# A change to a kernel

A Trainium2 kernel in Tile for eight cores. Each change is traced through the code before it is run; then its result is given, and at the end why.

## The inputs

From the reference program:

~~~python
kernel_name = 'mk_xattn_ffn_d1_seqx_r8_43a415'
~~~

The reference program's inputs, by name, type and shape, before any split over the cores:

~~~text
x: bfloat16 [128, 64, 128]
ctx_1024: bfloat16 [128, 64, 128]
L0_xattn_Wq: bfloat16 [128, 128]
L0_xattn_bq: bfloat16 [128]
L0_xattn_Wk: bfloat16 [128, 128]
L0_xattn_bk: bfloat16 [128]
L0_xattn_Wv: bfloat16 [128, 128]
L0_xattn_bv: bfloat16 [128]
L0_xattn_Wo: bfloat16 [128, 128]
L0_xattn_bo: bfloat16 [128]
L0_ffn_Wr: bfloat16 [8, 128]
L0_ffn_br: bfloat16 [8]
L0_ffn_W1: bfloat16 [8, 512, 128]
L0_ffn_b1: bfloat16 [8, 512]
L0_ffn_W2: bfloat16 [8, 128, 512]
L0_ffn_b2: bfloat16 [8, 128]
~~~

## The kernel

This version passes the check below.

~~~python
from contextlib import ExitStack
from concourse import bass, mybir
from concourse.masks import make_identity
BF = mybir.dt.bfloat16
F16 = mybir.dt.float16
F32 = mybir.dt.float32
I32 = mybir.dt.int32
ALU = mybir.AluOpType
ACTF = mybir.ActivationFunctionType
AX = mybir.AxisListType
R8 = ("core_a", "core_b", "hbm")
SHIFT = 0.0625
SCALE = float(8 ** -0.5)
NORM_LIMIT = 224.0
FORCE_SLOW = False
def input_shard_spec():
    return {
        "x": (R8, None, None),
        "ctx_1024": (R8, None, None),
        "L0_ffn_W1": (R8, None, None),
        "L0_ffn_b1": (R8, None),
        "L0_ffn_W2": (R8, None, None),
    }
def kernel(tc, ins, outs):
    nc = tc.nc
    V, S, G, P = nc.vector, nc.scalar, nc.gpsimd, nc.tensor
    groups = [list(range(8))]
    with ExitStack() as st:
        const = st.enter_context(tc.tile_pool(name="const", bufs=1))
        work = st.enter_context(tc.tile_pool(name="work", bufs=2))
        ps_s = st.enter_context(tc.tile_pool(name="ps_s", bufs=4, space=bass.MemoryType.PSUM))
        ps_a = st.enter_context(tc.tile_pool(name="ps_a", bufs=2, space=bass.MemoryType.PSUM))
        ps_g = st.enter_context(tc.tile_pool(name="ps_g", bufs=2, space=bass.MemoryType.PSUM))
        def pg(dt=F32, n=512):
            return ps_g.tile([128, n], dt, name="pg", tag="pg")
        def ps1():
            return ps_s.tile([128, 512], F32, name="ps", tag="ps")
        def pa(dt=F32, n=512):
            return ps_a.tile([128, n], dt, name="pa", tag="pa")
        def after(*insts):
            hold = ExitStack()
            for i in insts:
                hold.enter_context(tc.issue_after(i.ins))
            return hold
        S.preload_act_table_set("natural_log_exp_and_others")
        X = const.tile([128, 2, 4, 128], BF, name="X")
        C = const.tile([128, 2, 4, 128], BF, name="C")
        xv = ins["x"][:, :, :].rearrange("b s d -> (b s) d").rearrange("(g b p s) d -> g p b (s d)", g=2, b=2, s=2)
        cv = ins["ctx_1024"][:, :, :].rearrange("b s d -> (b s) d").rearrange("(g b p s) d -> g p b (s d)", g=2, b=2, s=2)
        Wn = const.tile([128, 4, 128], BF, name="Wn")
        W1n = const.tile([128, 4, 128], BF, name="W1n")
        W2n = const.tile([128, 512], BF, name="W2n")
        Wrn = const.tile([8, 128], BF, name="Wrn")
        bq_h = const.tile([128, 1], BF, name="bq_h")
        bv_r = const.tile([128, 128], BF, name="bv_r")
        bo_r = const.tile([128, 128], BF, name="bo_r")
        br_r = const.tile([128, 8], BF, name="br_r")
        b1_r = const.tile([128, 512], BF, name="b1_r")
        b2_r = const.tile([128, 1024], BF, name="b2_r")
        def pair(t, g):
            return t[:, g].rearrange("p (b s) d -> p b (s d)", b=2)
        def every_row(ap, n):
            return ap.unsqueeze(0).to_broadcast([128, n])
        nc.sync.dma_start(out=pair(X, 0), in_=xv[0])
        nc.scalar.dma_start(out=Wn[:, 1], in_=ins["L0_xattn_Wk"][:, :])
        nc.sync.dma_start(out=pair(C, 0), in_=cv[0])
        nc.scalar.dma_start(out=Wn[:, 0], in_=ins["L0_xattn_Wq"][:, :])
        nc.sync.dma_start(out=Wn[:, 2], in_=ins["L0_xattn_Wv"][:, :])
        nc.sync.dma_start(out=bq_h[:], in_=ins["L0_xattn_bq"][:].unsqueeze(1))
        nc.sync.dma_start(out=pair(C, 1), in_=cv[1])
        nc.sync.dma_start(out=pair(X, 1), in_=xv[1])
        nc.sync.dma_start(out=bv_r[:], in_=every_row(ins["L0_xattn_bv"][:], 128))
        nc.sync.dma_start(out=W1n[:], in_=ins["L0_ffn_W1"][0].rearrange("(b f) d -> f b d", f=128))
        nc.sync.dma_start(out=b1_r[:], in_=ins["L0_ffn_b1"][0:1, :].to_broadcast([128, 512]))
        nc.sync.dma_start(out=W2n[:], in_=ins["L0_ffn_W2"][0])
        nc.sync.dma_start(out=Wn[:, 3], in_=ins["L0_xattn_Wo"][:, :])
        nc.sync.dma_start(out=bo_r[:], in_=every_row(ins["L0_xattn_bo"][:], 128))
        nc.sync.dma_start(out=Wrn[:], in_=ins["L0_ffn_Wr"][:, :])
        nc.sync.dma_start(out=br_r[:], in_=every_row(ins["L0_ffn_br"][:], 8))
        nc.sync.dma_start(out=b2_r[:], in_=every_row(ins["L0_ffn_b2"][:, :].rearrange("e d -> (e d)"), 1024))
        ident = const.tile([128, 128], BF, name="ident")
        make_identity(nc, ident[:])
        eps = const.tile([128, 1], F32, name="eps")
        G.memset(eps[:], 1e-5)
        m16 = const.tile([128, 16], F32, name="m16")
        G.memset(m16[:], 1.0)
        G.affine_select(out=m16[:], in_=m16[:], pattern=[[-8, 16]], compare_op=ALU.is_ge, fill=0.0, base=0, channel_multiplier=1)
        G.affine_select(out=m16[:], in_=m16[:], pattern=[[8, 16]], compare_op=ALU.is_ge, fill=0.0, base=7, channel_multiplier=-1)
        m8 = const.tile([128, 8], F32, name="m8")
        G.tensor_tensor(out=m8[:], in0=m16[:, 0:8], in1=m16[:, 8:16], op=ALU.add)
        bq_c = const.tile([128, 1], F32, name="bq_c")
        G.tensor_copy(out=bq_c[:], in_=bq_h[:])
        VaM = const.tile([128, 2, 2112], BF, name="VaM")
        G.memset(VaM[:, 0].bitcast(F32), 0.0)
        hm = const.tile([128, 576], BF, name="hm")
        V.memset(hm[:].bitcast(F32), 0.0)
        def diag(t, b, n):
            a = 8 + 16 * b
            return t[64 * b:64 * b + 64, a:a + 32 * n].rearrange("p (h x) -> p h x", x=32)[:, :, 0:8]
        def window(t, h):
            a = 32 * h + 8 - 8 * (h % 2)
            return t[:, a:a + 32]
        for b in range(2):
            V.memset(diag(hm, b, 16), 1.0)
        ones = const.tile([128, 128], BF, name="ones")
        cap = const.tile([128, 128], BF, name="cap")
        tri = const.tile([128, 128], BF, name="tri")
        ident8 = const.tile([128, 128], BF, name="ident8")
        cen = const.tile([128, 128], BF, name="cen")
        WoP = const.tile([128, 4, 128], BF, name="WoP")
        e128 = const.tile([128, 8], F32, name="e128")
        e128h = const.tile([128, 8], BF, name="e128h")
        d8 = const.tile([128, 8], F32, name="d8")
        iota = const.tile([128, 1024], F16, name="iota")
        pcol = const.tile([128, 8], F32, name="pcol")
        idf16 = const.tile([128, 128], F16, name="idf16")
        idf32 = const.tile([128, 128], F32, name="idf32")
        m16b = const.tile([128, 16], BF, name="m16b")
        wst = const.tile([4, 2], F32, name="wst")
        def late_constants():
            G.memset(ones[:], 1.0)
            G.memset(cap[:], NORM_LIMIT / 128.0)
            G.affine_select(out=tri[:], in_=ones[:], pattern=[[1, 128]], compare_op=ALU.is_ge, fill=0.0, base=-1, channel_multiplier=-1)
            G.tensor_scalar(out=ident8[:], in0=ident[:], scalar1=1.0 / (128.0 * SHIFT), scalar2=None, op0=ALU.mult)
            G.tensor_scalar(out=cen[:], in0=ident[:], scalar1=-1.0 / 128.0, scalar2=None, op0=ALU.add)
            G.memset(WoP[:].bitcast(F32), 0.0)
            G.memset(VaM[:, 1].bitcast(F32), 0.0)
            G.iota(e128[:], pattern=[[128, 8]], base=0, channel_multiplier=0, allow_small_or_imprecise_dtypes=True)
            G.tensor_copy(out=e128h[:], in_=e128[:])
            G.iota(d8[:], pattern=[[-1, 8]], base=8, channel_multiplier=0, allow_small_or_imprecise_dtypes=True)
            G.iota(iota[:], pattern=[[1, 1024]], base=0, channel_multiplier=0, allow_small_or_imprecise_dtypes=True)
            G.iota(pcol[:], pattern=[[128, 8]], base=0, channel_multiplier=1, allow_small_or_imprecise_dtypes=True)
            G.tensor_copy(out=idf16[:], in_=ident[:])
            G.tensor_copy(out=idf32[:], in_=ident[:])
            G.tensor_copy(out=m16b[:], in_=m16[:])
            G.memset(wst[:], 1.0)
            G.memset(smax[:], 0.0)
            G.affine_select(out=wst[:, 0:1], in_=wst[:, 0:1], pattern=[[0, 1]], compare_op=ALU.is_ge, fill=0.0, base=1, channel_multiplier=-1)
            G.affine_select(out=wst[:, 1:2], in_=wst[:, 1:2], pattern=[[0, 1]], compare_op=ALU.is_ge, fill=0.0, base=-2, channel_multiplier=1)
        QT = const.tile([128, 2, 512], BF, name="QT")
        QM = const.tile([128, 2, 8, 512], BF, name="QM")
        KT = const.tile([128, 2, 512], BF, name="KT")
        OT = const.tile([128, 2, 2, 256], BF, name="OT")
        WT = const.tile([128, 3, 128], BF, name="WT")
        WoZ = const.tile([128, 4, 128], BF, name="WoZ")
        WrT = const.tile([128, 8], BF, name="WrT")
        Wmine = const.tile([128, 1024], BF, name="Wmine")
        Wall = const.tile([128, 8, 1024], BF, name="Wall")
        smax = const.tile([128, 2, 4], F32, name="smax")
        def rstd_of(mv, name):
            r = work.tile([128, 4], F32, name=name)
            S.activation(out=r[:], in_=mv[:, :, 1], func=ACTF.Ln, bias=eps[:])
            last = S.activation(out=r[:], in_=r[:], func=ACTF.Exp, scale=-0.5)
            return r, last
        def stats_of(src, name):
            st6 = work.tile([128, 4, 6], F32, name=name + "6")
            mv = work.tile([128, 4, 2], F32, name=name)
            for j in range(4):
                V.bn_stats(out=st6[:, j], in_=src(j))
            for j in range(4):
                V.bn_aggr(out=mv[:, j], in_=st6[:, j])
            return mv
        zero = const.tile([128, 512], BF, name="zero")
        def spin(n):
            ps = ps1()
            for _ in range(n):
                P.matmul(out=ps[:], lhsT=zero[:, 0:128], rhs=zero[:], start=True, stop=True)
        V.memset(zero[:].bitcast(F32), 0.0)
        def weights_a():
            pw = pg(BF)
            for i in (1, 0, 2):
                P.transpose(out=pw[:, i * 128:(i + 1) * 128], in_=Wn[:, i], identity=ident[:])
            return pw
        def weights_a2(pw):
            V.tensor_copy(out=WT[:].rearrange("p a b -> p (a b)"), in_=pw[:, 0:384])
        def perm(ap):
            return ap.rearrange("d (x w p) -> d w x p", x=4, w=4)
        def split(ap):
            return ap.rearrange("d (w x p) -> d w x p", x=4, w=4)
        def kproj_a(g):
            pc = pg(BF)
            for j in range(4):
                P.transpose(out=pc[:, j * 128:(j + 1) * 128], in_=C[:, g, j], identity=ident[:])
            return pc
        def kproj_c(g, pc):
            cT = work.tile([128, 512], BF, name="cT")
            (V.tensor_copy if g else S.copy)(out=split(cT[:]), in_=perm(pc[:]))
            return cT
        def kproj_b(g, cT):
            pk = pg()
            P.matmul(out=pk[:], lhsT=WT[:, 1], rhs=cT[:], start=True, stop=True)
            (V.tensor_copy if g else S.copy)(out=KT[:, g], in_=pk[:])
        def vproj(g, cT):
            pv = pg()
            P.matmul(out=pv[:].rearrange("p (a b) -> p a b", a=4), lhsT=ident[:], rhs=bv_r[:].unsqueeze(1).to_broadcast([128, 4, 128]), start=True, stop=False)
            for w in range(4):
                P.matmul(out=pv[:, w * 128:(w + 1) * 128], lhsT=cT[:, w * 128:(w + 1) * 128], rhs=WT[:, 2], start=False, stop=(w == 3))
            for b in range(2):
                (V.tensor_copy if b else S.copy)(out=diag(VaM[:, g], b, 64), in_=pv[64 * b:64 * b + 64].rearrange("p (h d) -> p h d", d=8))
        def qproj_a(g):
            mv = stats_of(lambda j: X[:, g, j], "mv1")
            r, last = rstd_of(mv, "r1")
            return mv, r, last
        def qproj_b(g, mv, r):
            xn = work.tile([128, 4, 128], BF, name="xn")
            for j in range(4):
                V.tensor_scalar(out=xn[:, j], in0=X[:, g, j], scalar1=mv[:, j, 0:1], scalar2=r[:, j:j + 1], op0=ALU.subtract, op1=ALU.mult)
            px = pg(BF)
            for j in range(4):
                P.transpose(out=px[:, j * 128:(j + 1) * 128], in_=xn[:, j], identity=ident[:])
            xT = work.tile([128, 512], BF, name="xT")
            xcopy = V.tensor_copy(out=split(xT[:]), in_=perm(px[:]))
            return xT, xcopy
        def qproj_c(g, xT):
            pq = pg()
            P.matmul(out=pq[:], lhsT=WT[:, 0], rhs=xT[:], start=True, stop=True)
            qcopy = S.activation(out=QT[:, g], in_=pq[:], func=ACTF.Identity, bias=bq_c[:])
            return qcopy
        def qmask(g):
            last = {}
            for s in range(8):
                if s in (2, 6):
                    last["G"] = G.tensor_scalar(out=QM[:, g, s], in0=QT[:, g], scalar1=m8[:, s:s + 1], scalar2=1.0, op0=ALU.mult, op1=ALU.mult)
                elif s == 4:
                    last["S"] = S.mul(out=QM[:, g, s], in_=QT[:, g], mul=m8[:, s:s + 1])
                else:
                    last["V"] = V.tensor_scalar(out=QM[:, g, s], in0=QT[:, g], scalar1=m8[:, s:s + 1], scalar2=None, op0=ALU.mult)
            return list(last.values())
        sqs = {}
        def guard_squares(g):
            sq = work.tile([128, 2, 512], BF, name="sq")
            G.tensor_tensor(out=sq[:, 0], in0=QT[:, g], in1=QT[:, g], op=ALU.mult)
            G.tensor_tensor(out=sq[:, 1], in0=KT[:, g], in1=KT[:, g], op=ALU.mult)
            sqs[g] = sq
        def guard_stats(g):
            sq = sqs[g]
            pn = pg(F32, 128)
            for a in range(2):
                for j in range(4):
                    P.matmul(out=pn[:, (a * 4 + j) * 16:(a * 4 + j + 1) * 16], lhsT=sq[:, a, j * 128:(j + 1) * 128], rhs=m16b[:], start=True, stop=True)
            V.tensor_reduce(out=smax[:, g, 0:2], in_=pn[:].rearrange("p (a b) -> p a b", a=2), axis=AX.X, op=ALU.max)
        def attn(g, slow=False):
            if slow:
                for s in range(8):
                    V.tensor_scalar(out=QM[:, g, s], in0=KT[:, g], scalar1=m8[:, s:s + 1], scalar2=None, op0=ALU.mult)
            kv = KT[:, g].rearrange("d (i k) -> d i k", i=8)
            qn = QT[:, g].rearrange("d (i k) -> d i k", i=8)
            qv = QM[:, g].rearrange("d s (i q) -> d s i q", i=8)
            pav = [pa(), pa()]
            Es = work.tile([128, 4, 16, 64], BF, name="E", bufs=2)
            def scores(w):
                ps = [ps1(), ps1()]
                for b in range(2):
                    for hf in range(2):
                        rs = slice(64 * hf, 64 * hf + 64)
                        P.matmul(out=ps[hf][64 * b:64 * b + 64], lhsT=(qn if slow else kv)[rs, 2 * w + b], rhs=qv[rs, :, 2 * w + b], start=True, stop=True)
                return ps
            def probs(w, ps):
                E = Es[:, w]
                if not slow:
                    for hf in range(2):
                        S.activation(out=E[:, 8 * hf:8 * hf + 8].rearrange("p h q -> p (h q)"), in_=ps[hf][:], func=ACTF.Exp, scale=SCALE)
                    return
                mx = work.tile([128, 16], F32, name="smx")
                D = work.tile([128, 16, 64], F32, name="D", bufs=1)
                for hf in range(2):
                    hs = slice(8 * hf, 8 * hf + 8)
                    ps3 = ps[hf][:].rearrange("p (s k) -> p s k", k=64)
                    V.tensor_reduce(out=mx[:, hs], in_=ps3, axis=AX.X, op=ALU.max)
                    V.tensor_tensor(out=D[:, hs], in0=ps3, in1=mx[:, hs].unsqueeze(2).to_broadcast([128, 8, 64]), op=ALU.subtract)
                En = work.tile([128, 16, 64], BF, name="En", bufs=1)
                S.activation(out=En[:], in_=D[:], func=ACTF.Exp, scale=SCALE)
                for b in range(2):
                    pt = pg(BF, 1024)
                    bs = slice(64 * b, 64 * b + 64)
                    for h in range(16):
                        P.transpose(out=pt[bs, h * 64:(h + 1) * 64], in_=En[bs, h], identity=ident[bs, bs])
                    V.tensor_copy(out=E[bs].rearrange("p h q -> p (h q)"), in_=pt[bs])
            pend = [scores(0), scores(1)]
            yield
            for w in range(4):
                probs(w, pend.pop(0))
                if w < 2:
                    pend.append(scores(w + 2))
                for x in range(2):
                    for h2 in range(2):
                        for c in range(4):
                            h = 8 * x + 2 * c + h2
                            P.matmul(out=pav[x][32 * c:32 * c + 32, w * 64:(w + 1) * 64], lhsT=window(VaM[:, g, w * 512:], h), rhs=Es[:, w, h], start=(w == 0 and h2 == 0), stop=False)
                if w % 2:
                    u = w // 2
                    for x in range(2):
                        for h2 in range(2):
                            for c in range(4):
                                h = 8 * x + 2 * c + h2
                                P.matmul(out=pav[x][32 * c:32 * c + 32, 256 + u * 128:256 + (u + 1) * 128].rearrange("p (r q) -> p r q", r=2), lhsT=window(hm[:], h), rhs=Es[:, 2 * u:2 * u + 2, h], start=False, stop=(u == 1 and h2 == 1))
                yield
            for x in range(2):
                rec = work.tile([128, 256], F32, name="rec")
                S.activation(out=rec[:], in_=pav[x][:, 256:512], func=ACTF.Ln)
                S.activation(out=rec[:], in_=rec[:], func=ACTF.Exp, scale=-1.0)
                V.tensor_tensor(
                    out=OT[:, g, x].rearrange("d (s w p) -> d w s p", s=2, w=4),
                    in0=pav[x][:, 0:256].rearrange("d (w s p) -> d w s p", s=2, w=4),
                    in1=rec[:].rearrange("d (w s p) -> d w s p", s=2, w=4),
                    op=ALU.mult,
                )
        def x1_matmuls(pz, g, tiles, last):
            n = len(tiles)
            a, b = tiles[0], tiles[-1] + 1
            P.matmul(out=pz[:], lhsT=ident[:], rhs=X[:, g, a:b].rearrange("p j d -> p (j d)"), start=True, stop=False)
            P.matmul(out=pz[:].rearrange("p (a b) -> p a b", a=n), lhsT=ident[:], rhs=bo_r[:].unsqueeze(1).to_broadcast([128, n, 128]), start=False, stop=False)
            for x in range(2):
                for j in tiles:
                    P.matmul(out=pz[:, (j - a) * 128:(j - a + 1) * 128], lhsT=OT[:, g, x, (j % 2) * 128:(j % 2 + 1) * 128], rhs=WoZ[:, 2 * x + j // 2], start=False, stop=(last and x == 1 and j == b - 1))
        def x1_halves(g):
            halves = [pa(F32, 256), pa(F32, 256)]
            for c in range(2):
                x1_matmuls(halves[c], g, [2 * c, 2 * c + 1], False)
            return halves
        def route(g):
            pz = pg()
            x1_matmuls(pz, g, [0, 1, 2, 3], True)
            mv = stats_of(lambda j: pz[:, j * 128:(j + 1) * 128], "mv2")
            r, _ = rstd_of(mv, "r2")
            xn = work.tile([128, 4, 128], BF, name="xn2")
            px = pg(BF)
            for j in range(4):
                V.tensor_scalar(out=xn[:, j], in0=pz[:, j * 128:(j + 1) * 128], scalar1=mv[:, j, 0:1], scalar2=r[:, j:j + 1], op0=ALU.subtract, op1=ALU.mult)
            for j in range(4):
                P.transpose(out=px[:, j * 128:(j + 1) * 128], in_=xn[:, j], identity=ident[:])
            xT = work.tile([128, 512], BF, name="xT2")
            V.tensor_copy(out=xT[:], in_=px[:])
            pl = pg(F32, 32)
            pl3 = pl[:].rearrange("p (j e) -> p j e", j=4)
            P.matmul(out=pl3, lhsT=ident[:], rhs=br_r[:].unsqueeze(1).to_broadcast([128, 4, 8]), start=True, stop=False)
            for j in range(4):
                P.matmul(out=pl3[:, j], lhsT=xT[:, j * 128:(j + 1) * 128], rhs=WrT[:], start=False, stop=(j == 3))
            mx = work.tile([128, 4], F32, name="mx")
            V.tensor_reduce(out=mx[:], in_=pl3, axis=AX.X, op=ALU.max)
            w = work.tile([128, 4, 8], F32, name="w")
            V.tensor_tensor(out=w[:], in0=pl3, in1=mx[:].unsqueeze(2).to_broadcast([128, 4, 8]), op=ALU.is_equal)
            V.tensor_tensor(out=w[:], in0=w[:], in1=d8[:].unsqueeze(1).to_broadcast([128, 4, 8]), op=ALU.mult)
            V.tensor_reduce(out=mx[:], in_=w[:], axis=AX.X, op=ALU.max)
            oh = work.tile([128, 4, 8], BF, name="oh")
            V.tensor_tensor(out=oh[:], in0=w[:], in1=mx[:].unsqueeze(2).to_broadcast([128, 4, 8]), op=ALU.is_equal)
            pr = pg(F32, 40)
            pr3 = pr[:, 0:32].rearrange("p (j e) -> p j e", j=4)
            P.matmul(out=pr3, lhsT=ident[:], rhs=e128h[:].unsqueeze(1).to_broadcast([128, 4, 8]), start=True, stop=False)
            P.matmul(out=pr3, lhsT=tri[:], rhs=oh[:], start=False, stop=False)
            for s in range(1, 4):
                P.matmul(out=pr3[:, s:], lhsT=ones[:], rhs=oh[:, 0:4 - s], start=False, stop=False)
            for j in range(4):
                P.matmul(out=pr[:, 32:40], lhsT=cap[:], rhs=oh[:, j], start=False, stop=(j == 3))
            pos = pick(oh, pr3, "pos")
            return xn, oh, pos, pr
        def pick(oh, vals, name):
            t = work.tile([128, 4, 8], F32, name=name + "t")
            V.tensor_tensor(out=t[:], in0=vals, in1=oh[:], op=ALU.mult)
            o = work.tile([128, 4], F32, name=name)
            V.tensor_reduce(out=o[:], in_=t[:], axis=AX.X, op=ALU.add)
            return o
        def matrices(pos, pool_share):
            ph = work.tile([128, 4], F16, name="ph")
            V.tensor_copy(out=ph[:], in_=pos[:])
            Pm = work.tile([128, 4, 1024], BF, name="Pm", bufs=2)
            for j in range(4):
                V.tensor_scalar(out=Pm[:, j], in0=iota[:], scalar1=pos[:, j:j + 1], scalar2=None, op0=ALU.is_equal)
            pp = pg()
            for j in range(4):
                P.matmul(out=pp[:, j * 128:(j + 1) * 128], lhsT=ph[:, j:j + 1].to_broadcast([128, 128]), rhs=idf16[:], start=True, stop=True)
            prow = work.tile([128, 512], F16, name="prow")
            S.copy(out=prow[:], in_=pp[:])
            PT = work.tile([128, 8, 512], BF, name="PT", bufs=2)
            for e in range(8):
                if e in pool_share:
                    G.tensor_scalar(out=PT[:, e], in0=prow[:], scalar1=pcol[:, e:e + 1], scalar2=None, op0=ALU.is_equal)
                else:
                    V.tensor_scalar(out=PT[:, e], in0=prow[:], scalar1=pcol[:, e:e + 1], scalar2=None, op0=ALU.is_equal)
            return Pm, PT
        def weights_o():
            for x in range(2):
                for b in range(2):
                    G.tensor_copy(out=WoP[:, 2 * x + b].rearrange("p (c b r) -> p c b r", c=4, b=2)[:, :, b], in_=Wn[:, 3, x * 64:(x + 1) * 64].rearrange("p (c r) -> p c r", c=4))
            pw = ps_s.tile([128, 1024], BF, name="ps", tag="ps")
            for k in range(4):
                P.transpose(out=pw[:, k * 128:(k + 1) * 128], in_=WoP[:, k], identity=ident[:])
            V.tensor_copy(out=WoZ[:].rearrange("p a b -> p (a b)"), in_=pw[:, 0:512])
            pr_ = ps_s.tile([128, 1024], BF, name="ps", tag="ps")
            P.transpose(out=pr_[:, 0:8], in_=Wrn[:], identity=ident[0:8, 0:8])
            V.tensor_copy(out=WrT[:], in_=pr_[:, 0:8])
        def weights_b():
            pt = ps_s.tile([128, 1024], BF, name="ps", tag="ps")
            for f in range(4):
                P.transpose(out=pt[:, f * 128:(f + 1) * 128], in_=W1n[:, f], identity=ident[:])
            W1T = const.tile([128, 512], BF, name="W1T")
            V.tensor_copy(out=W1T[:], in_=pt[:, 0:512])
            p1 = ps1()
            P.matmul(out=p1[:], lhsT=ident8[:], rhs=b1_r[:], start=True, stop=False)
            P.matmul(out=p1[:], lhsT=cen[:], rhs=W1T[:], start=False, stop=True)
            V.tensor_copy(out=Wmine[:, 0:512], in_=p1[:])
            p2 = ps_s.tile([128, 1024], BF, name="ps", tag="ps")
            for f in range(4):
                P.transpose(out=p2[:, f * 128:(f + 1) * 128], in_=W2n[:, f * 128:(f + 1) * 128], identity=ident[:])
            V.tensor_copy(out=Wmine[:, 512:1024], in_=p2[:, 0:512])
            gather(Wall, Wmine)
        def gather(dst, src):
            with tc.collective(replica_groups=groups, shared_outs=[dst[:]], sems=1) as cc:
                (recv,) = cc.sems
                inc = cc.remote_dma_broadcast_einops(dst[:], src[:], remote_sem=recv, repeat="R p f -> S p R f")
                cc.wait_inc(recv, inc, acquire=[dst[:]])
        ov = outs[0][:, :, :].rearrange("b s d -> (b s d)").rearrange("(r g c p f) -> g c p r f", r=8, g=2, p=128, c=2)
        def experts(xn, Pm, PT, pyu, last):
            xs = work.tile([128, 1024], BF, name="xs")
            for hf in range(2):
                px = ps1()
                for j in range(4):
                    P.matmul(out=px[:], lhsT=xn[:, j], rhs=Pm[:, j, hf * 512:(hf + 1) * 512], start=(j == 0), stop=(j == 3))
                if hf:
                    S.activation(out=xs[:, 512:1024], in_=px[:], func=ACTF.Copy, bias=SHIFT)
                else:
                    V.tensor_scalar(out=xs[:, 0:512], in0=px[:], scalar1=SHIFT, scalar2=None, op0=ALU.add)
            Y = work.tile([128, 8, 128], BF, name="Y")
            Hs = {}
            def up(e):
                ph = ps1()
                H = work.tile([128, 512], BF, name="H", bufs=4)
                for f in range(4):
                    P.matmul(out=ph[:, f * 128:(f + 1) * 128], lhsT=Wall[:, e, f * 128:(f + 1) * 128], rhs=xs[:, e * 128:(e + 1) * 128], start=True, stop=True)
                if e % 2:
                    V.tensor_relu(out=H[:], in_=ph[:])
                else:
                    S.activation(out=H[:], in_=ph[:], func=ACTF.Relu)
                Hs[e] = H
            def down(e2):
                py = ps1()
                P.matmul(out=py[:, 0:256], lhsT=ident[:], rhs=b2_r[:, e2 * 256:(e2 + 1) * 256], start=True, stop=False)
                for k in range(2):
                    e = 2 * e2 + k
                    for f in range(4):
                        P.matmul(out=py[:, k * 128:(k + 1) * 128], lhsT=Hs[e][:, f * 128:(f + 1) * 128], rhs=Wall[:, e, 512 + f * 128:512 + (f + 1) * 128], start=False, stop=(k == 1 and f == 3))
                S.copy(out=Y[:, 2 * e2:2 * e2 + 2].rearrange("p a b -> p (a b)"), in_=py[:, 0:256])
            def back(e2):
                for j in range(4):
                    for e in (2 * e2, 2 * e2 + 1):
                        P.matmul(out=pyu[j // 2][:, (j % 2) * 128:(j % 2 + 1) * 128], lhsT=PT[:, e, j * 128:(j + 1) * 128], rhs=Y[:, e], start=False, stop=(last and e == 7 and j % 2 == 1))
            up(0)
            up(1)
            up(2)
            down(0)
            up(3)
            up(4)
            down(1)
            back(0)
            up(5)
            up(6)
            down(2)
            back(1)
            up(7)
            down(3)
            back(2)
            back(3)
        res = [[const.tile([128, 256], BF, name=f"res{g}{c}") for c in range(2)] for g in range(2)]
        every = [[const.tile([128, 8, 256], BF, name=f"every{g}{c}") for c in range(2)] for g in range(2)]
        def emit(g, c, pyu):
            (V.tensor_copy if c else S.copy)(out=res[g][c][:], in_=pyu[c][:])
            gather(every[g][c], res[g][c])
            nc.sync.dma_start(out=ov[g, c], in_=every[g][c][:])
        def moe(g, xn, Pm, PT):
            pyu = x1_halves(g)
            experts(xn, Pm, PT, pyu, True)
            emit(g, 0, pyu)
            emit(g, 1, pyu)
        def slow_group(g):
            for _ in attn(g, slow=True):
                pass
            xn, oh, rank, _ = route(g)
            esel = pick(oh, e128[:].unsqueeze(1).to_broadcast([128, 4, 8]), "esel")
            pyu = x1_halves(g)
            V.tensor_tensor(out=rank[:], in0=rank[:], in1=esel[:], op=ALU.subtract)
            for p in range(4):
                t = work.tile([128, 4], F32, name="tp")
                a = work.tile([128, 4], F32, name="ap")
                b = work.tile([128, 4], F32, name="bp")
                V.tensor_scalar(out=t[:], in0=rank[:], scalar1=-128.0 * p, scalar2=None, op0=ALU.add)
                V.tensor_scalar(out=a[:], in0=t[:], scalar1=0.0, scalar2=None, op0=ALU.is_ge)
                V.tensor_scalar(out=b[:], in0=t[:], scalar1=128.0, scalar2=None, op0=ALU.is_lt)
                V.tensor_tensor(out=a[:], in0=a[:], in1=b[:], op=ALU.mult)
                V.tensor_tensor(out=t[:], in0=t[:], in1=esel[:], op=ALU.add)
                V.tensor_scalar(out=t[:], in0=t[:], scalar1=1.0, scalar2=None, op0=ALU.add)
                V.tensor_tensor(out=t[:], in0=t[:], in1=a[:], op=ALU.mult)
                V.tensor_scalar(out=t[:], in0=t[:], scalar1=-1.0, scalar2=None, op0=ALU.add)
                Pm, PT = matrices(t, ())
                experts(xn, Pm, PT, pyu, p == 3)
            emit(g, 0, pyu)
            emit(g, 1, pyu)
        allst = const.tile([128, 8, 8], F32, name="allst")
        flag = const.tile([1, 1], I32, name="flag")
        def make_flag():
            gather(allst, smax[:].rearrange("p a b -> p (a b)"))
            m = work.tile([128, 8], F32, name="fm")
            V.tensor_reduce(out=m[:], in_=allst[:].rearrange("p r c -> p c r"), axis=AX.X, op=ALU.max)
            m4 = work.tile([128, 4], F32, name="fm4")
            V.tensor_tensor(out=m4[:], in0=m[:, 0:4], in1=m[:, 4:8], op=ALU.max)
            pf = pg(F32, 130)
            P.transpose(out=pf[0:4, 0:128], in_=m4[:], identity=idf32[:])
            m1 = work.tile([4, 1], F32, name="fm1")
            V.tensor_reduce(out=m1[:], in_=pf[0:4, 0:128], axis=AX.X, op=ALU.max)
            pf2 = pf[:, 128:130]
            P.matmul(out=pf2[0:1, :], lhsT=m1[:], rhs=wst[:], start=True, stop=True)
            m0 = work.tile([1, 1], F32, name="fm0")
            V.tensor_reduce(out=m0[:], in_=pf2[0:1, :], axis=AX.X, op=ALU.max)
            V.tensor_scalar(out=flag[:], in0=m0[:], scalar1=-1.0 if FORCE_SLOW else NORM_LIMIT, scalar2=None, op0=ALU.is_gt)
        def heavy(g):
            rt = route(g)
            V.tensor_reduce(out=smax[:, g, 2:3], in_=rt[3][:, 32:40], axis=AX.X, op=ALU.max)
            return rt[0], matrices(rt[2], (3, 7))
        with tc.block(schedule_with_timeline_sim=True):
            spin(7)
            pw = weights_a()
            mv, r, r0 = qproj_a(0)
            pc = kproj_a(0)
            spin(1)
            weights_a2(pw)
            with after(r0):
                c0 = kproj_c(0, pc)
            xT, xc0 = qproj_b(0, mv, r)
            kproj_b(0, c0)
            spin(1)
            q0 = qproj_c(0, xT)
            done = qmask(0)
            spin(2)
            a0 = attn(0)
            next(a0)
            with after(xc0):
                mv, r, _ = qproj_a(1)
            with after(q0, *done):
                late_constants()
                vproj(0, c0)
                next(a0)
                c1 = kproj_c(1, kproj_a(1))
                xT, _ = qproj_b(1, mv, r)
                qproj_c(1, xT)
                done = qmask(1)
                kproj_b(1, c1)
                next(a0)
                weights_o()
                weights_b()
                vproj(1, c1)
                for _ in a0:
                    pass
            with after(*done):
                guard_squares(0)
                guard_squares(1)
            x0, m0 = heavy(0)
            for _ in attn(1):
                pass
            guard_stats(0)
            guard_stats(1)
            x1, m1 = heavy(1)
            moe(0, x0, *m0)
            make_flag()
            moe(1, x1, *m1)
        fl = nc.values_load(flag[0:1, 0:1], min_val=0, max_val=1)
        with tc.If(fl != 0):
            slow_group(0)
            slow_group(1)
~~~

## The check

Each version is built for the chip and then run in the instruction-level simulator with its race detector on. The run must end, and the outputs must be finite and agree with the reference within bounds. A version can fail by a data race, a semaphore race, a deadlock, NaN or inf, wrong values, a read of memory that it has not written, or a refusal by the build. The simulator fills memory that was never written with NaN and refuses most reads of bytes that still belong to an earlier tile. Tile gives a tile its slot at its first write; tiles of one tag take their slots in the order in which the code first writes them, while other ready work may be reordered; a deadlock over slots is found when the kernel is built. The race detector takes semaphore waits and drains, with what follows from them, as order. Queue order serves between TensorE's matmuls and transposes, except in the row-tile case below; on another engine it does not order a compute instruction's write after an earlier compute instruction's read, whatever the distance. It also counts as data races, when nothing orders them, two engines on one PSUM bank and 32-partition quadrant, reads included; two matmuls from different row tiles of one tiling mode into one bank and quadrant; and two Pool instructions in which different Q7 cores both read or both write the same 16 partitions, the cores being counted from each operand's start partition. A wait on an engine's compute instruction covers its earlier compute instructions. Most reads of SBUF or PSUM bytes last written under another tensor's name are refused, padding included.

## Change 1, to the kernel above

~~~diff
--- before.py
+++ after.py
@@ -117,13 +117,12 @@
         idf32 = const.tile([128, 128], F32, name="idf32")
         m16b = const.tile([128, 16], BF, name="m16b")
         wst = const.tile([4, 2], F32, name="wst")
+        G.tensor_scalar(out=ident8[:], in0=ident[:], scalar1=1.0 / (128.0 * SHIFT), scalar2=None, op0=ALU.mult)
+        G.tensor_scalar(out=cen[:], in0=ident[:], scalar1=-1.0 / 128.0, scalar2=None, op0=ALU.add)
         def late_constants():
             G.memset(ones[:], 1.0)
             G.memset(cap[:], NORM_LIMIT / 128.0)
             G.affine_select(out=tri[:], in_=ones[:], pattern=[[1, 128]], compare_op=ALU.is_ge, fill=0.0, base=-1, channel_multiplier=-1)
-            G.tensor_scalar(out=ident8[:], in0=ident[:], scalar1=1.0 / (128.0 * SHIFT), scalar2=None, op0=ALU.mult)
-            G.tensor_scalar(out=cen[:], in0=ident[:], scalar1=-1.0 / 128.0, scalar2=None, op0=ALU.add)
-            G.memset(WoP[:].bitcast(F32), 0.0)
             G.memset(VaM[:, 1].bitcast(F32), 0.0)
             G.iota(e128[:], pattern=[[128, 8]], base=0, channel_multiplier=0, allow_small_or_imprecise_dtypes=True)
             G.tensor_copy(out=e128h[:], in_=e128[:])
@@ -221,8 +220,6 @@
             for s in range(8):
                 if s in (2, 6):
                     last["G"] = G.tensor_scalar(out=QM[:, g, s], in0=QT[:, g], scalar1=m8[:, s:s + 1], scalar2=1.0, op0=ALU.mult, op1=ALU.mult)
-                elif s == 4:
-                    last["S"] = S.mul(out=QM[:, g, s], in_=QT[:, g], mul=m8[:, s:s + 1])
                 else:
                     last["V"] = V.tensor_scalar(out=QM[:, g, s], in0=QT[:, g], scalar1=m8[:, s:s + 1], scalar2=None, op0=ALU.mult)
             return list(last.values())
@@ -313,12 +310,12 @@
             for x in range(2):
                 for j in tiles:
                     P.matmul(out=pz[:, (j - a) * 128:(j - a + 1) * 128], lhsT=OT[:, g, x, (j % 2) * 128:(j % 2 + 1) * 128], rhs=WoZ[:, 2 * x + j // 2], start=False, stop=(last and x == 1 and j == b - 1))
-        def x1_halves(g):
+        def x1_halves(g, pa=pa):
             halves = [pa(F32, 256), pa(F32, 256)]
             for c in range(2):
                 x1_matmuls(halves[c], g, [2 * c, 2 * c + 1], False)
             return halves
-        def route(g):
+        def route(g, pg=pg):
             pz = pg()
             x1_matmuls(pz, g, [0, 1, 2, 3], True)
             mv = stats_of(lambda j: pz[:, j * 128:(j + 1) * 128], "mv2")
@@ -360,7 +357,7 @@
             o = work.tile([128, 4], F32, name=name)
             V.tensor_reduce(out=o[:], in_=t[:], axis=AX.X, op=ALU.add)
             return o
-        def matrices(pos, pool_share):
+        def matrices(pos, pg=pg):
             ph = work.tile([128, 4], F16, name="ph")
             V.tensor_copy(out=ph[:], in_=pos[:])
             Pm = work.tile([128, 4, 1024], BF, name="Pm", bufs=2)
@@ -371,38 +368,41 @@
                 P.matmul(out=pp[:, j * 128:(j + 1) * 128], lhsT=ph[:, j:j + 1].to_broadcast([128, 128]), rhs=idf16[:], start=True, stop=True)
             prow = work.tile([128, 512], F16, name="prow")
             S.copy(out=prow[:], in_=pp[:])
+            return Pm, prow
+        def masks(prow, pool_share):
             PT = work.tile([128, 8, 512], BF, name="PT", bufs=2)
             for e in range(8):
                 if e in pool_share:
                     G.tensor_scalar(out=PT[:, e], in0=prow[:], scalar1=pcol[:, e:e + 1], scalar2=None, op0=ALU.is_equal)
                 else:
                     V.tensor_scalar(out=PT[:, e], in0=prow[:], scalar1=pcol[:, e:e + 1], scalar2=None, op0=ALU.is_equal)
-            return Pm, PT
-        def weights_o():
+            return PT
+        def weights_o_pool():
+            G.memset(WoP[:].bitcast(F32), 0.0)
             for x in range(2):
                 for b in range(2):
                     G.tensor_copy(out=WoP[:, 2 * x + b].rearrange("p (c b r) -> p c b r", c=4, b=2)[:, :, b], in_=Wn[:, 3, x * 64:(x + 1) * 64].rearrange("p (c r) -> p c r", c=4))
-            pw = ps_s.tile([128, 1024], BF, name="ps", tag="ps")
+        def weights_o():
+            pw = pg(BF, 1024)
             for k in range(4):
                 P.transpose(out=pw[:, k * 128:(k + 1) * 128], in_=WoP[:, k], identity=ident[:])
             V.tensor_copy(out=WoZ[:].rearrange("p a b -> p (a b)"), in_=pw[:, 0:512])
-            pr_ = ps_s.tile([128, 1024], BF, name="ps", tag="ps")
-            P.transpose(out=pr_[:, 0:8], in_=Wrn[:], identity=ident[0:8, 0:8])
-            V.tensor_copy(out=WrT[:], in_=pr_[:, 0:8])
+            P.transpose(out=pw[:, 512:520], in_=Wrn[:], identity=ident[0:8, 0:8])
+            V.tensor_copy(out=WrT[:], in_=pw[:, 512:520])
         def weights_b():
-            pt = ps_s.tile([128, 1024], BF, name="ps", tag="ps")
+            pt = pg(BF, 1024)
             for f in range(4):
                 P.transpose(out=pt[:, f * 128:(f + 1) * 128], in_=W1n[:, f], identity=ident[:])
             W1T = const.tile([128, 512], BF, name="W1T")
-            V.tensor_copy(out=W1T[:], in_=pt[:, 0:512])
-            p1 = ps1()
+            S.copy(out=W1T[:], in_=pt[:, 0:512])
+            p1 = pg()
             P.matmul(out=p1[:], lhsT=ident8[:], rhs=b1_r[:], start=True, stop=False)
             P.matmul(out=p1[:], lhsT=cen[:], rhs=W1T[:], start=False, stop=True)
-            V.tensor_copy(out=Wmine[:, 0:512], in_=p1[:])
-            p2 = ps_s.tile([128, 1024], BF, name="ps", tag="ps")
+            S.copy(out=Wmine[:, 0:512], in_=p1[:])
+            p2 = pg(BF, 1024)
             for f in range(4):
                 P.transpose(out=p2[:, f * 128:(f + 1) * 128], in_=W2n[:, f * 128:(f + 1) * 128], identity=ident[:])
-            V.tensor_copy(out=Wmine[:, 512:1024], in_=p2[:, 0:512])
+            S.copy(out=Wmine[:, 512:1024], in_=p2[:, 0:512])
             gather(Wall, Wmine)
         def gather(dst, src):
             with tc.collective(replica_groups=groups, shared_outs=[dst[:]], sems=1) as cc:
@@ -410,7 +410,7 @@
                 inc = cc.remote_dma_broadcast_einops(dst[:], src[:], remote_sem=recv, repeat="R p f -> S p R f")
                 cc.wait_inc(recv, inc, acquire=[dst[:]])
         ov = outs[0][:, :, :].rearrange("b s d -> (b s d)").rearrange("(r g c p f) -> g c p r f", r=8, g=2, p=128, c=2)
-        def experts(xn, Pm, PT, pyu, last):
+        def experts(xn, Pm, prow, pool_share, pyu, last):
             xs = work.tile([128, 1024], BF, name="xs")
             for hf in range(2):
                 px = ps1()
@@ -420,6 +420,7 @@
                     S.activation(out=xs[:, 512:1024], in_=px[:], func=ACTF.Copy, bias=SHIFT)
                 else:
                     V.tensor_scalar(out=xs[:, 0:512], in0=px[:], scalar1=SHIFT, scalar2=None, op0=ALU.add)
+            PT = masks(prow, pool_share)
             Y = work.tile([128, 8, 128], BF, name="Y")
             Hs = {}
             def up(e):
@@ -466,9 +467,10 @@
             (V.tensor_copy if c else S.copy)(out=res[g][c][:], in_=pyu[c][:])
             gather(every[g][c], res[g][c])
             nc.sync.dma_start(out=ov[g, c], in_=every[g][c][:])
-        def moe(g, xn, Pm, PT):
-            pyu = x1_halves(g)
-            experts(xn, Pm, PT, pyu, True)
+        def moe(g, xn, Pm, prow, pyu=None):
+            if pyu is None:
+                pyu = x1_halves(g)
+            experts(xn, Pm, prow, (3, 7), pyu, True)
             emit(g, 0, pyu)
             emit(g, 1, pyu)
         def slow_group(g):
@@ -490,8 +492,8 @@
                 V.tensor_scalar(out=t[:], in0=t[:], scalar1=1.0, scalar2=None, op0=ALU.add)
                 V.tensor_tensor(out=t[:], in0=t[:], in1=a[:], op=ALU.mult)
                 V.tensor_scalar(out=t[:], in0=t[:], scalar1=-1.0, scalar2=None, op0=ALU.add)
-                Pm, PT = matrices(t, ())
-                experts(xn, Pm, PT, pyu, p == 3)
+                Pm, prow = matrices(t)
+                experts(xn, Pm, prow, (), pyu, p == 3)
             emit(g, 0, pyu)
             emit(g, 1, pyu)
         allst = const.tile([128, 8, 8], F32, name="allst")
@@ -502,7 +504,7 @@
             V.tensor_reduce(out=m[:], in_=allst[:].rearrange("p r c -> p c r"), axis=AX.X, op=ALU.max)
             m4 = work.tile([128, 4], F32, name="fm4")
             V.tensor_tensor(out=m4[:], in0=m[:, 0:4], in1=m[:, 4:8], op=ALU.max)
-            pf = pg(F32, 130)
+            pf = pa(F32, 130)
             P.transpose(out=pf[0:4, 0:128], in_=m4[:], identity=idf32[:])
             m1 = work.tile([4, 1], F32, name="fm1")
             V.tensor_reduce(out=m1[:], in_=pf[0:4, 0:128], axis=AX.X, op=ALU.max)
@@ -511,10 +513,10 @@
             m0 = work.tile([1, 1], F32, name="fm0")
             V.tensor_reduce(out=m0[:], in_=pf2[0:1, :], axis=AX.X, op=ALU.max)
             V.tensor_scalar(out=flag[:], in0=m0[:], scalar1=-1.0 if FORCE_SLOW else NORM_LIMIT, scalar2=None, op0=ALU.is_gt)
-        def heavy(g):
-            rt = route(g)
+        def heavy(g, pool):
+            rt = route(g, pool)
             V.tensor_reduce(out=smax[:, g, 2:3], in_=rt[3][:, 32:40], axis=AX.X, op=ALU.max)
-            return rt[0], matrices(rt[2], (3, 7))
+            return rt[0], matrices(rt[2], pool)
         with tc.block(schedule_with_timeline_sim=True):
             spin(7)
             pw = weights_a()
@@ -534,33 +536,36 @@
             next(a0)
             with after(xc0):
                 mv, r, _ = qproj_a(1)
+            with after(q0):
+                weights_b()
             with after(q0, *done):
-                late_constants()
+                xT, _ = qproj_b(1, mv, r)
+                weights_o_pool()
                 vproj(0, c0)
                 next(a0)
                 c1 = kproj_c(1, kproj_a(1))
-                xT, _ = qproj_b(1, mv, r)
                 qproj_c(1, xT)
                 done = qmask(1)
                 kproj_b(1, c1)
+                late_constants()
                 next(a0)
+                next(a0)
+                vproj(1, c1)
                 weights_o()
-                weights_b()
-                vproj(1, c1)
                 for _ in a0:
                     pass
             with after(*done):
                 guard_squares(0)
                 guard_squares(1)
-            x0, m0 = heavy(0)
+            x0, m0 = heavy(0, pg)
             for _ in attn(1):
                 pass
+            x1, m1 = heavy(1, pa)
+            moe(0, x0, *m0)
             guard_stats(0)
             guard_stats(1)
-            x1, m1 = heavy(1)
-            moe(0, x0, *m0)
             make_flag()
-            moe(1, x1, *m1)
+            moe(1, x1, *m1, pyu=x1_halves(1, pg))
         fl = nc.values_load(flag[0:1, 0:1], min_val=0, max_val=1)
         with tc.If(fl != 0):
             slow_group(0)
~~~

### Trace

1. The hunks, in order.
- `ident8` and `cen` move out of `late_constants` to the setup code; `WoP`'s memset leaves it.
- `qmask`: s == 4 goes from ScalarE to VectorE.
- `x1_halves` gets `pa=pa`, `route` and `matrices` get `pg=pg`: the PSUM tag becomes a parameter.
- `matrices` returns `Pm, prow`; a new `masks` makes `PT` inside `experts`.
- `weights_o` splits; its PSUM goes from tag "ps" to one "pg" tile holding both `WoZ` and `WrT` sources.
- `weights_b`: tag "ps" to "pg", copies to ScalarE.
- `moe`, `slow_group`, `heavy`: new argument lists; `make_flag` takes `pf` from `pa`.
- Block: `weights_b` earlier, `late_constants` later, `heavy(1, pa)` before `moe(0)`, `guard_stats` after it, `x1_halves(1, pg)`.

2. Moved constants: is any read before its writer? `ident8` and `cen` read `ident[:]`, written by `make_identity` above them, and `weights_b` now comes after both. `late_constants` now follows `kproj_b(1, c1)`. Its products are `ones`, `cap`, `tri`, `e128`, `e128h`, `d8`, `iota`, `pcol`, `idf16`, `idf32`, `m16b`, `wst`, `smax` and `VaM[:, 1]`. Between the old and new places stand `weights_b`, `qproj_b(1)`, `weights_o_pool`, `vproj(0)`, one step of `a0`, and the group 1 projections. `vproj(0)` and `attn(0)` touch `VaM[:, 0]` only, whose memset is in setup. The group 1 projections read `ident`, `WT`, `bq_c` and `m8`. None of the list is read there. `vproj(1, c1)` fills the diagonals of `VaM[:, 1]` and still follows the memset in code order, so the memset cannot wipe them.

3. `WoP`: `weights_o_pool` does the memset, then four G copies from `Wn[:, 3]`, loaded by DMA in setup. The memset and copies overlap on one engine. Both start at partition 0, so each Q7 core keeps its own 16 partitions, and Tile records the write-after-write. `weights_o` reads it later. Order holds.

4. `qmask` without ScalarE: slots s = 0, 1, 3, 4, 5, 7 are written by V and 2, 6 by G, so all eight are filled. `done` now has a G and a V instruction. `after(q0, *done)` still has `q0` for ScalarE. The edges are only issue order, and the data order comes from Tile's tracking of `QM`.

5. `weights_o`: could two engines meet in one bank? `pw = pg(BF, 1024)` is 1024 × 2 = 2048 bytes, one whole bank. The lines are four transposes into 0:512, a V copy of 0:512, a transpose of `Wrn[:]` into 512:520, and a V copy of 512:520. The V read and the second transpose share all quadrants of a bank at different columns. Because both are in one tensor, Tile's same-bank tracking serializes the pair: the last transpose waits for the `WoZ` copy, which waited for the first four. That wait also separates the K = 8 transpose from the K = 128 ones, so no row-tile question is left. Nothing accumulates there; the width 8 is even and byte 1024 is 4-byte aligned, so the two-at-a-time word writes described by the Trainium skill on PSUM fall on their own addresses.

6. `weights_b`: `S.copy` reads bf16 and fp32 PSUM and writes bf16 SBUF, which ScalarE may do. `p1` opens with `start=True` in its own bank. The "pg" order is now: pw, pc, px, pk, pq, pt, p1, p2, px(1), pv(0), pc(1), pq(1), pk(1), pv(1), pw(o). With two slots, pt needs pk's release (the KT copy, already possible), p1 needs pq's release, which is `q0` itself. p2 needs pt's release, the W1T copy, which follows `q0` on ScalarE by edge; `q0` needs nothing later. px(1) needs p1's copy. No reader waits for a later pg tile.

7. `heavy(0, pg)`: pz, px, pl, pr, pp. pz's first matmul may start early, as it reads only `X`, but it is then released only after `OT(0)`. Does `OT(0)` need a later pg tile? `attn` without slow uses "ps" and "pa" only, and vproj's tiles are earlier in the tag. At px, one slot holds pz; pl takes pz's after the `xn` scalings; pr takes px's; pp takes pl's after the `oh` chain reads it. pr is read by `pick` and the smax reduce. It closes.

8. `heavy(1, pa)`: the "pa" sequence is pav(0) ×2, pav(1) ×2, pz, px, pl, pr, pp, pyu(0) ×2, pf, then the slow tiles. `pa` accepts the calls `pool()`, `(BF)`, `(F32, 32)`, `(F32, 40)`; all fit one bank. pz takes pav(1)[0] after its OT multiply. pyu(0)[0] and [1] need pr and pp freed, by the smax reduce and the `prow` copy. Both are independent of `moe(0)`. pf then waits for an `emit(0, ·)` copy, which depends only on `experts` in "ps". In the pg tag pn(0), pn(1), then pyu(1) ×2; pn is freed by its `smax` reduce. `make_flag` needs no pg tile, and `moe(1)` waits for none held by the flag. No cycle appears.

9. `prow` now lives from `matrices` to `masks`. Tag "prow" has `bufs=2`: prow(0) and prow(1) are both live before `moe(0)`, exactly two. The slow path's third waits for masks(0). `xn2`, `Pm` and `PT` hold two likewise, and `PT(1)` follows PT(0). `experts` builds `PT` before `back(0)` reads it. No trip finds a third live tile.

10. Argument plumbing: `heavy` returns `(xn, (Pm, prow))`; `moe(0, x0, *m0)` and `moe(1, x1, *m1, pyu=...)` match. `slow_group` passes `()` as pool share. The default `pg=pg` is evaluated when both helpers exist.

11. Guard: `smax` is memset in `late_constants`, column 2 is written by each `heavy`, and 0:2 by `guard_stats` after `moe(0)`; `make_flag` gathers after both. The two `sq` tiles fit `bufs=2`. Column 3 stays zero, so no unwritten byte travels.

12. Generator: `next(a0)` runs scores, w = 0, w = 1, w = 2, and the loop finishes w = 3 plus the normalisation before `heavy(0)`. Collectives keep the order Wall, group 0 twice, flag, group 1 twice, alike on every core. Wall's sources are the two `Wmine` halves, both copied before the gather.

13. Weighing: no fault followed to its end. The riskiest new access is the second transpose into `pw[:, 512:520]` beside the V read of `pw[:, 0:512]`, closed by both being slices of the one tile from `pw = pg(BF, 1024)`. Next comes slot order in "pa", closed in step 8. The forecast is that this version passes.

Verdict before the run: it passes the check (chance of passing: 87 in 100).

### Result

The version passed the check.

## Why change 1 passed

A near version read memory that it had not written, or went out of bounds:

~~~text
concourse.bass_interp.WorkerFailure: Worker process crashed during simulation: 1 (exit code 1), 2 (exit code 1), 3 (exit code 1), 4 (exit code 1), 5 (exit code 1), 6 (exit code 1), 7 (exit code 1), 8 (exit code 1)
Worker 1 raised RuntimeError: Attempt to read data for sbuf tensor ident8_163 (id: 28) accessed memory that's uninitialized
(The other workers' errors are in this exception's `raised`, and on stderr.)
~~~

From that version to this one:

~~~diff
--- before.py
+++ after.py
@@ -118,10 +118,10 @@
         m16b = const.tile([128, 16], BF, name="m16b")
         wst = const.tile([4, 2], F32, name="wst")
+        G.tensor_scalar(out=ident8[:], in0=ident[:], scalar1=1.0 / (128.0 * SHIFT), scalar2=None, op0=ALU.mult)
+        G.tensor_scalar(out=cen[:], in0=ident[:], scalar1=-1.0 / 128.0, scalar2=None, op0=ALU.add)
         def late_constants():
             G.memset(ones[:], 1.0)
             G.memset(cap[:], NORM_LIMIT / 128.0)
             G.affine_select(out=tri[:], in_=ones[:], pattern=[[1, 128]], compare_op=ALU.is_ge, fill=0.0, base=-1, channel_multiplier=-1)
-            G.tensor_scalar(out=ident8[:], in0=ident[:], scalar1=1.0 / (128.0 * SHIFT), scalar2=None, op0=ALU.mult)
-            G.tensor_scalar(out=cen[:], in0=ident[:], scalar1=-1.0 / 128.0, scalar2=None, op0=ALU.add)
             G.memset(VaM[:, 1].bitcast(F32), 0.0)
             G.iota(e128[:], pattern=[[128, 8]], base=0, channel_multiplier=0, allow_small_or_imprecise_dtypes=True)
~~~

The place most easily broken is the early `weights_b()`. It now runs under `with after(q0):`, while `late_constants()` comes only after `kproj_b(1, c1)`. `weights_b` has `P.matmul(out=p1[:], lhsT=ident8[:], rhs=b1_r[:], start=True, stop=False)` and the next matmul with `lhsT=cen[:]`. Tile tracks dependencies in the order in which the code writes accesses, so a read traced before any write is not made to wait for the later write.

The two lines `G.tensor_scalar(out=ident8[:], ...)` and `G.tensor_scalar(out=cen[:], ...)`, placed before `def late_constants()`, keep this right: both writers are traced before the block. In the near version they stood inside `late_constants`, and its message names exactly `ident8`, as uninitialized memory. `cen` would have been exposed likewise; the message stops at the first read. In the kernel before the change, `late_constants()` preceded `weights_b()` in the block, which protected both.

The other products of `late_constants` are read later than its new place: `VaM[:, 1]` by `attn(1)`, after `vproj(1, c1)` has filled its diagonals, and the rest by `route`, `matrices`, `masks`, `guard_stats`, `make_flag` and the slow path. `WoP` has its memset in `weights_o_pool`, before its copies.

The trace in hindsight. The forecast was right. Step 2 decided it: `ident8` and `cen` are written in setup and "`weights_b` now comes after both", and the remaining late products were searched for early readers.

Step 1 is wrong in giving `slow_group` a new argument list: `slow_group(g)` keeps its own, and only its calls of `matrices` and `experts` change. Step 6 is tighter than the slots require in "px(1) needs p1's copy": its own list has pt, p1, p2, px(1), and with two slots px(1) needs whichever of p1 and p2 frees first, p1's copy being the earlier in the code. Neither changes the outcome. Step 12 is correct in "group 0 twice, flag, group 1 twice"; the gathers of the slow arm come after these, inside `tc.If`.

The pass settles the doubts over "pg" and "pa" slots and the shared `pw` bank for the simulator; the chip is not run.

To carry over. When a helper is moved ahead of a routine that fills constants, list every constant the helper reads and check that each one's writer is still traced before it.
